# A change to a kernel

A Trainium2 kernel in raw Bass. Each change is traced through the code before it is run; then its result is given, and at the end why.

## The inputs

From the reference program:

~~~python
kernel_name = 'mk_recurrent_d2_jaxref_r8_3ac51d'
~~~

The reference program's inputs, by name, type and shape:

~~~text
L0_attn_x: float32 [8, 512, 128]
L0_attn_W: float32 [128, 384]
L0_attn_b: float32 [384]
L0_ffn_ln_g: float32 [128]
L0_ffn_ln_b: float32 [128]
L0_ffn_aw1: float32 [128, 512]
L0_ffn_ab1: float32 [512]
L0_ffn_aw2: float32 [512, 128]
L0_ffn_ab2: float32 [128]
L0_ffn_gate_w: float32 [128, 6]
L0_ffn_gate_b: float32 [6]
L0_ffn_ew1: float32 [6, 128, 256]
L0_ffn_eb1: float32 [6, 256]
L0_ffn_ew2: float32 [6, 256, 128]
L0_ffn_eb2: float32 [6, 128]
L0_ffn_gens: float32 [4, 128, 128]
L0_ffn_gc_w: float32 [256, 1]
L0_ffn_gc_b: float32 [1]
L1_attn_Mq: float32 [128, 512]
L1_attn_Mk: float32 [128, 512]
L1_attn_Mv: float32 [128, 128]
L1_ffn_Wg: float32 [128, 8]
L1_ffn_bg: float32 [8]
L1_ffn_W1: float32 [8, 128, 512]
L1_ffn_b1: float32 [8, 512]
L1_ffn_W2: float32 [8, 512, 128]
L1_ffn_b2: float32 [8, 128]
~~~

## The kernel

This version passes the check below. Parts that the changes do not touch are left out, as marked.

~~~python
import itertools
from contextlib import ExitStack
import concourse.bass as bass
from concourse import mybir
F32 = mybir.dt.float32
F32R = mybir.dt.float32r
ALU = mybir.AluOpType
ACT = mybir.ActivationFunctionType
AX = mybir.AxisListType
P = 128
EPS = 1e-5
BIG = 3.0e38
TAYLOR = 12
SQUARE = 4
def recurrent_d2_kernel(nc, x, W, b, ln_g, ln_b, aw1, ab1, aw2, ab2, gate_w, gate_b, ew1, eb1, ew2, eb2,
                        gens, gc_w, gc_b, Mq, Mk, Mv, Wg, bg, W1, b1, W2, b2, out):
    B, T, D = x.shape
    TT = T // P
    NT = B * TT
    AC = aw1.shape[1] // P
    E0, H0 = ew1.shape[0], ew1.shape[2]
    EC = H0 // P
    E1, H1 = W1.shape[0], W1.shape[2]
    HC = H1 // P
    G = gens.shape[0]
    HEADS = 8
    KS = Mq.shape[1] // HEADS
    HT = T // HEADS
    VD = D // HEADS
# ... lines 30 to 34 left out
    ROW_B1 = ROW_EB1 + E0 * EC
    ROWS = ROW_B1 + E1 * HC
    with ExitStack() as ctx:
# ... lines 38 to 42 left out
        def sem(name):
            return ctx.enter_context(nc.semaphore(name))
        x_all = sb("x_all", [P, NT, D])
        ident = sb("ident", [P, P])
        cols = sb("cols", [P, ROWS])
        mq, mk = (sb(n, [P, HEADS * KS]) for n in ("mq", "mk"))
        mv = sb("mv", [P, D])
        wg = sb("wg", [P, E1])
        bg_c = sb("bg_c", [E1, 1])
        w_1 = sb("w_1", [P, E1, H1])
        xn_all = sb("xn_all", [P, NT, D])
        xn2T = sb("xn2T", [P, B * T])
        oh_all = sb("oh_all", [P, NT, E1])
        w_2 = sb("w_2", [P, E1 * HC, D])
        b2_sb = sb("b2_sb", [E1, D])
        rev = sb("rev", [P, TT, E1])
        half_neg = sb("half_neg", [P, NT])
        s_all = sbe("s_all", [P, NT, D])
# ... lines 61 to 86 left out
        bn = sbe("bn", [P, NT, 6])
        mv_st = sbe("mv_st", [P, NT, 2])
        ve = sbe("ve", [P, NT])
        rs1 = sbe("rs1", [P, NT])
        rs2 = sbe("rs2", [P, NT])
# ... lines 92 to 94 left out
        psum = [banks[:, i, :] for i in range(8)]
# ... lines 96 to 100 left out
        col = lambda i: cols[:, i:i + 1]
        batch = lambda t, n, i: t[:, bass.ds(i * n, n)]
# ... lines 103 to 116 left out
        def _(sp):
# ... lines 118 to 128 left out
            sp.dma_start(rows[ROW_B1:ROWS, :], b1.rearrange("e (c p) -> (e c) p", p=P)).then_inc(ld_w, 16)
# ... lines 130 to 148 left out
            sp.dma_start(w_1[:, :, :], W1.rearrange("e d h -> d e h")).then_inc(ld_late, 16)
# ... lines 150 to 152 left out
        def _(pool):
            pool.memset(ident[:, :], 0.0).then_inc(cst, 1)
            pool.memset(cmask[:, :], 0.0).then_inc(cst, 1)
            pool.memset(half_neg[:, :], -0.5).then_inc(cst, 1)
            for e in range(E1):
                pool.memset(rev[:, :, e:e + 1], float(E1 - e)).then_inc(cst, 1)
# ... lines 159 to 162 left out
            pool.wait_ge(cst, 6 + E1)
            pool.affine_select(out=ident[:, :], in_=ident[:, :], compare_op=ALU.not_equal, fill=1.0,
# ... lines 165 to 169 left out
            def step(ins):
                ins.then_inc(st_pool, 1)
# ... lines 172 to 174 left out
            step(pool.tensor_scalar(ve[:, :], var, EPS, None, ALU.add))
            step(pool.tensor_tensor(rs1[:, :], ve[:, :], half_neg[:, :], ALU.pow))
            step(pool.tensor_tensor(ve[:, :], rs1[:, :], rs1[:, :], ALU.mult))
            step(pool.tensor_tensor(ve[:, :], ve[:, :], var, ALU.mult))
            step(pool.tensor_scalar(ve[:, :], ve[:, :], EPS, None, ALU.add))
            pool.tensor_tensor(rs2[:, :], ve[:, :], half_neg[:, :], ALU.pow).then_inc(st_ok, 1)
        N_CST = 8 + E1
        @blk.tensor
        def _(pe):
            pe.wait_ge(cst, N_CST)
            pe.wait_ge(ld_w, N_LD)
            pe.transpose(psum[0][:, 0:ROWS], rows[:, :], ident[0:ROWS, 0:ROWS]).then_inc(colsT, 1)
            for g in range(G):
                mm = pe.transpose(psum[1][:, g * P:(g + 1) * P], gA[:, g, :], ident[:, :])
            mm.then_inc(e_mm, 1)
            for q in range(E0 * EC // 4):
                for i in range(4):
                    mm = pe.transpose(psum[5 + q][:, i * P:(i + 1) * P], w_e2[:, 4 * q + i, :], ident[:, :])
            mm.then_inc(r_mm, 1)
            pe.transpose(psum[2][:, 0:E0], eb2_sb[:, :], ident[0:E0, 0:E0]).then_inc(r_mm, 1)
# ... lines 195 to 199 left out
        def _(dve):
# ... lines 201 to 204 left out
            dve.wait_ge(bias_ok, NT)
            for t in range(NT):
# ... lines 207 to 209 left out
            dve.tensor_copy(cols[:, :], psum[0][:, 0:ROWS]).then_inc(cols_ok, 1)
            dve.wait_ge(cols_ok, 1)
            dve.tensor_scalar(bqs[:, :], col(ROW_B), SC0, None, ALU.mult).then_inc(cols_ok, 1)
            dve.wait_ge(ld_w, N_LD)
            dve.tensor_scalar(gcb_half[:, :], gcb_bc[:, :], 0.5, None, ALU.mult).then_inc(cols_ok, 1)
            dve.wait_ge(e_mm, 1)
            dve.tensor_scalar(gAT[:, :, :], psum[1][:, :].rearrange("p (g d) -> p g d", g=G),
                              2.0 ** -SQUARE, None, ALU.mult).then_inc(cols_ok, 1)
            dve.wait_ge(cst, N_CST)
            dve.tensor_copy(gE[:, :, :], ident[:, :].unsqueeze(1).broadcast_to([P, G, D])).then_inc(cols_ok, 1)
# ... lines 220 to 267 left out
        def _(pool):
            with pool.Fori(0, LOOPS) as i:
                for par in range(2):
                    bt = 2 * i + par
                    pool.wait_ge(a_T, bt * 2 + 2)
                    for t in range(TT):
                        pool.wait_ge(a_xs, bt * TT + t + 1)
                        pool.tensor_tensor(xh[par][:, t, :], xs[par][:, t, :],
                                           rs2[:, bass.ds(bt * TT + t, 1)].broadcast_to([P, D]), ALU.mult)\
                            .then_inc(a_xh, 1)
                    pool.tensor_copy(xn_all[:, bass.ds(bt * TT, TT), :], xs[par][:, :, :]).then_inc(a_keep, 1)
# ... lines 279 to 291 left out
        def _(pe):
            pe.wait_ge(r_ev, 2)
            pe.wait_ge(e_ev, 1)
            def turn_xs(bt, par):
                pe.wait_ge(a_xs, (bt + 1) * TT)
                pe.wait_ge(a_xT, bt + 1)
                for t in range(TT):
                    mm = pe.transpose(psum[0][:, t * P:(t + 1) * P], xs[par][:, t, :], ident[:, :])
                mm.then_inc(a_T, 1)
            def turn_xh(bt, par):
                pe.wait_ge(a_xh, (bt + 1) * TT)
                pe.wait_ge(a_x2T, bt + 1)
                for t in range(TT):
                    mm = pe.transpose(psum[1][:, t * P:(t + 1) * P], xh[par][:, t, :], ident[:, :])
                mm.then_inc(a_T, 1)
            def exp_round(r, bank):
                if not isinstance(r, int) or r < TURNED:
# ... lines 309 to 312 left out
                elif r == TURNED:
                    pe.wait_ge(e_ev, e_done(r))
                    for g in range(G):
                        mm = pe.transpose(psum[bank][:, g * P:(g + 1) * P], gE[:, g, :], ident[:, :])
                elif r < SQUARED + SQUARE:
# ... lines 318 to 333 left out
            def batch(bt, par, more, rounds):
                def after(i):
                    for r in rounds.get(i, []):
# ... lines 337 to 339 left out
                        elif more:
# ... lines 341 to 359 left out
                def turn(t):
                    pe.wait_ge(a_p, bt * TT + t + 3)
                    pe.wait_ge(a_pTs, bt * TT + t + 1)
                    for c in range(t + 1):
                        mm = pe.transpose(psum[6][:, c * P:(c + 1) * P], pr[t % 2][:, c * P:(c + 1) * P],
                                          ident[:, :])
# ... lines 366 to 377 left out
                if more:
                    pe.wait_ge(e_ev, e_done(rounds[1][0] + 1) if isinstance(bt, int) else rounds[1][0] + 2)
# ... lines 380 to 409 left out
        def _(act):
            act.sem_inc(a_xT, 1)
            act.sem_inc(a_q, 2)
            act.sem_inc(a_p, 2)
# ... lines 414 to 418 left out
            def batch(bt, par, more, rounds):
                act.wait_ge(a_qkv, bt * 3 + 1)
                act.activation(qT[par][:, :], psum[2][:, :], ACT.Identity, bias=bqs[:, 0:1], scale=SC0)\
                    .then_inc(a_q, 1)
                act.wait_ge(a_qkv, bt * 3 + 2)
                act.activation(kT[par][:, :], psum[3][:, :], ACT.Identity, bias=col(ROW_B + 1), scale=1.0)\
                    .then_inc(a_q, 1)
                for t in range(TT):
# ... lines 427 to 429 left out
                    act.activation(pr[t % 2][:, 0:(t + 1) * P], psum[4 + t % 2][:, 0:(t + 1) * P], ACT.Exp,
                                   bias=nm0[:, t % 2:t % 2 + 1], scale=1.0,
# ... lines 432 to 436 left out
        def _(dve):
            dve.sem_inc(a_T, 4)
            dve.sem_inc(a_x2T, 1)
            dve.sem_inc(a_v, 1)
            dve.sem_inc(a_pT, 2)
            dve.sem_inc(a_rz, 2)
            dve.sem_inc(a_pTs, 1)
            dve.sem_inc(a_os, 2)
            dve.wait_ge(st_ok, 1)
            groups = lambda a: a.rearrange("p (g d) -> p g d", g=G)
            def norm(bt, par):
                dve.wait_ge(a_T, bt * 2 + 1)
                dve.wait_ge(a_keep, bt + 1)
                for t in range(TT):
                    g = bt * TT + t
                    dve.tensor_scalar(xs[par][:, t, :], x_all[:, bass.ds(g, 1), :].rearrange("p a d -> p (a d)"),
                                      mv_st[:, bass.ds(g, 1), 0], rs1[:, bass.ds(g, 1)],
                                      ALU.subtract, ALU.mult).then_inc(a_xs, 1)
            def store_x2T(bt):
                dve.wait_ge(a_T, bt * 2 + 2 + 4)
                dve.tensor_scalar(xn2T[:, bass.ds(bt * T, T)], psum[1][:, :], col(ROW_G), col(ROW_LB),
                                  ALU.mult, ALU.add).then_inc(a_x2T, 1)
            def store_round(r, bank):
                dve.wait_ge(e_mm, r + 2)
                if not isinstance(r, int) or r < TURNED:
                    dve.scalar_tensor_tensor(gE[:, :, :], groups(psum[bank][:, :]), coef[:, bass.ds(r, 1)],
                                             ident[:, :].unsqueeze(1).broadcast_to([P, G, D]),
                                             ALU.mult, ALU.add).then_inc(e_ev, 1)
                elif r == TURNED:
                    dve.tensor_copy(gET[:, :, :], groups(psum[bank][:, :])).then_inc(e_ev, 1)
                elif r < SQUARED + SQUARE:
# ... lines 468 to 474 left out
            def batch(bt, par, more, rounds):
# ... lines 476 to 482 left out
                dve.tensor_tensor(va[par][:, :, :], psum[2][:, :].rearrange("p (t d) -> p t d", t=TT),
                                  bv_bc[:, :].unsqueeze(1).broadcast_to([P, TT, D]), ALU.add).then_inc(a_v, 1)
                def top(t):
                    s = psum[4 + t % 2]
                    dve.wait_ge(a_s, bt * TT + t + 1)
                    dve.tensor_tensor(s[:, t * P:(t + 1) * P], s[:, t * P:(t + 1) * P], cmask[:, :],
                                      ALU.add).then_inc(a_dm, 1)
# ... lines 490 to 499 left out
                def store_values(t):
                    dve.wait_ge(a_rz, bt * TT + t + 3)
                    dve.wait_ge(a_o, bt * TT + t + 3)
                    dve.tensor_scalar(s_all[:, bass.ds(bt * TT + t, 1), :].rearrange("p a d -> p (a d)"),
                                      psum[VBANK[t % 2]][:, 0:P], rz0[:, t % 2:t % 2 + 1], None,
                                      ALU.mult).then_inc(a_os, 1)
# ... lines 506 to 532 left out
        def _(sp):
            sp.sem_inc(a_keep, 2)
            sp.sem_inc(a_o, 2)
# ... lines 536 to 542 left out
        wT = sbe("wT", [E1, T])
# ... lines 544 to 579 left out
        sc3, tie3 = (sbe(n, [P, TT, E1]) for n in ("sc3", "tie3"))
# ... lines 581 to 584 left out
        def _(pool):
            pool.wait_ge(ld_late, N_LATE)
            pool.tensor_scalar(mq[:, :], mq[:, :], SC1, None, ALU.mult).then_inc(mq_ok, 1)
            with pool.Fori(0, B) as bt:
# ... lines 589 to 591 left out
                pool.tensor_copy(xn_all[:, bass.ds(bt * TT, TT), :], xs3[:, :, :]).then_inc(f_k3, 1)
        @blk.tensor
        def _(pe):
# ... lines 595 to 598 left out
            def next_T(bt):
                pe.wait_ge(f_xs3, bt + 1)
                pe.wait_ge(f_ba, bt + 2)
                for t in range(TT):
                    mm = pe.transpose(psum[7][:, t * P:(t + 1) * P], xs3[:, t, :], ident[:, :])
                mm.then_inc(f_T3, 1)
            def next_scores(bt):
                pe.wait_ge(f_Ts3, bt + 1)
                pe.matmul(psum[7][0:E1, :], wg[:, :], xn2T[:, bass.ds(bt * T, T)], start=True, stop=True)\
                  .then_inc(f_lg3, 1)
            def next_turn(bt):
                pe.wait_ge(f_lgs3, bt + 1)
                for t in range(TT):
                    mm = pe.transpose(psum[7][:, t * P:(t + 1) * P], lgT3[:, t * P:(t + 1) * P], ident[:, :])
                mm.then_inc(f_lg3, 1)
            def batch_products(bt, follow):
                xb = xn2T[:, bass.ds(bt * T, T)]
# ... lines 616 to 643 left out
                for n in range(CH):
# ... lines 645 to 647 left out
                    if n == 1:
                        pe.wait_ge(f_lgs, bt + 1)
                        for t in range(TT):
                            mm = pe.transpose(psum[7][:, t * P:(t + 1) * P], lgT[:, t * P:(t + 1) * P], ident[:, :])
                        mm.then_inc(f_lg, 1)
                    if n == 7:
                        pe.wait_ge(f_w, bt + 1)
                        for t in range(TT):
                            mm = pe.transpose(psum[7][0:E0, t * P:(t + 1) * P], wf[:, t, :], ident[:, :])
# ... lines 657 to 674 left out
        def _(act):
            act.sem_inc(f_h, NU)
            act.wait_ge(cols_ok, 3)
            def round_x(bt):
                act.wait_ge(f_up, bt * CH)
                act.activation(xb_hi[:, :], xn2T[:, bass.ds(bt * T, T)], ACT.Copy).then_inc(f_xh, 1)
# ... lines 681 to 683 left out
            def gate_tanh(bt):
                act.wait_ge(f_gz, bt + 1)
                act.activation(gt[:, :], gz[:, :], ACT.Tanh, bias=gcb_half[:, 0:1], scale=0.5).then_inc(f_gt, 1)
            def silu_tanh(bt):
                act.wait_ge(f_r, bt + 1)
                act.activation(tanh_r[:, :, :], ta[:, :, :], ACT.Tanh, scale=0.5).then_inc(f_tr, 1)
            def next_store(bt):
                act.wait_ge(f_T3, bt + 2)
                act.activation(xn2T[:, bass.ds(bt * T, T)], psum[7][:, :], ACT.Copy).then_inc(f_Ts3, 1)
            def chunks(bt, follow, more=True):
                for n in range(CH):
                    act.wait_ge(f_up, bt * CH + n + 1)
                    act.wait_ge(f_dn, bt * CH + n + 1)
                    act.activation(hid[n % NU][:, :], psum[n % NU][:, :], ACT.Gelu,
                                   bias=col((ROW_AB1 if n < AC else ROW_EB1 - AC) + n), scale=1.0).then_inc(f_h, 1)
                    if n == 3 and follow:
                        gate_tanh(bt - 1)
                    if n == 4:
                        act.wait_ge(f_dm, bt + 1)
                        act.activation(th[:, :], dm[:, :], ACT.Tanh, scale=0.5).then_inc(f_th, 1)
# ... lines 704 to 717 left out
        def _(dve):
            dve.sem_inc(f_dn, NU)
            dve.sem_inc(f_T3, 1)
            dve.sem_inc(f_k3, 1)
            dve.sem_inc(f_ab, 1)
            dve.sem_inc(f_ba, 1)
            dve.sem_inc(f_ea, 2)
            dve.sem_inc(f_s3, 2)
            dve.wait_ge(a_keep, B + 2)
            b3 = lambda a: a.unsqueeze(2).broadcast_to([P, TT, E0])
            FOLLOW = TT + 1 + 2 + 2 + 4
            def chain(base):
                k = [0]
                def step(ins, last=False):
                    ins.then_inc(f_c, 1)
# ... lines 733 to 735 left out
            def gate_mix(bt, step):
                dve.wait_ge(f_gt, bt + 1)
                step(dve.tensor_scalar(gt[:, :], gt[:, :], 0.5, 0.5, ALU.mult, ALU.add))
                for t in range(TT):
                    step(dve.scalar_tensor_tensor(ta[:, t, :], tb[:, t, :], gt[:, t:t + 1], abel[:, t, :],
                                                  ALU.mult, ALU.add))
                dve.tensor_tensor(ta[:, :, :], ta[:, :, :], xn_all[:, bass.ds(bt * TT, TT), :], ALU.add)\
                   .then_inc(f_r, 1)
            def finish(bt, step):
                dve.wait_ge(f_tr, bt + 1)
                step(dve.scalar_tensor_tensor(ta[:, :, :], tanh_r[:, :, :], 1.0, ta[:, :, :], ALU.add, ALU.mult))
                step(dve.scalar_tensor_tensor(ta[:, :, :], ta[:, :, :], 0.5, s_all[:, bass.ds(bt * TT, TT), :],
                                              ALU.mult, ALU.mult))
                xb = x_all[:, bass.ds(bt * TT, TT), :]
                dve.tensor_tensor(xb, xb, ta[:, :, :], ALU.add).then_inc(f_x1, 1)
            def next_stats(bt, step):
                dve.wait_ge(f_x1, bt + 1)
                xt = lambda t: x_all[:, bass.ds(bt * TT + t, 1), :].rearrange("p a d -> p (a d)")
                dve.memset(ve3[:, 0:TT // 2], EPS)
                for t in range(TT):
                    ins = dve.bn_stats(bn3[:, t, :], xt(t))
                step(ins)
                dve.memset(ve3[:, TT // 2:TT], EPS)
                for t in range(TT):
                    ins = dve.bn_aggr(mv3[:, t, :], bn3[:, t, :])
                step(ins)
                dve.tensor_tensor(ve3[:, :], ve3[:, :], mv3[:, :, 1], ALU.add).then_inc(f_v3, 1)
            def next_norm(bt):
                xt = lambda t: x_all[:, bass.ds(bt * TT + t, 1), :].rearrange("p a d -> p (a d)")
# ... lines 765 to 767 left out
                for t in range(TT):
                    ins = dve.tensor_scalar(xs3[:, t, :], xt(t), mv3[:, t, 0:1], r3[:, t:t + 1],
                                            ALU.subtract, ALU.mult)
                ins.then_inc(f_xs3, 1)
            def next_scores(bt):
                dve.wait_ge(f_lg3, bt * 2 + 1)
                dve.tensor_scalar(lgT3[0:E1, :], psum[7][0:E1, :], bg_c[:, 0:1], None, ALU.add).then_inc(f_lgs3, 1)
            def next_route(bt, step):
                d3 = lambda a: a.unsqueeze(2).broadcast_to([P, TT, E1])
                dve.wait_ge(f_lg3, bt * 2 + 2)
                dve.tensor_copy(sc3[:, :, :], psum[7][:, :].rearrange("p (t q) -> p t q", t=TT)[:, :, 0:E1])\
# ... lines 779 to 782 left out
                step(dve.tensor_tensor(tie3[:, :, :], tie3[:, :, :], rev[:, :, :], ALU.mult))
                step(dve.tensor_reduce(mt3[:, :], tie3[:, :, :], AX.X, ALU.max))
                dve.tensor_tensor(oh_all[:, bass.ds(bt * TT, TT), :], tie3[:, :, :], d3(mt3[:, :]), ALU.is_equal)\
                   .then_inc(f_oh3, 1)
            def rest_of_x(bt):
                dve.wait_ge(f_xh, bt + 1)
                dve.tensor_tensor(xb_lo[:, :], xn2T[:, bass.ds(bt * T, T)], xb_hi[:, :].bitcast(F32),
                                  ALU.subtract).then_inc(f_xl, 1)
            rest_of_x(0)
            def batch_steps(bt, base, follow, more=True):
                step, k = chain(base)
                dve.wait_ge(f_lg, bt * 2 + 1)
                dve.tensor_scalar(lgT[0:E0, :], psum[7][0:E0, :], gate_bc[:, 0:1], None, ALU.add).then_inc(f_lgs, 1)
                dve.wait_ge(f_lg, bt * 2 + 2)
                step(dve.tensor_copy(lg0[:, :, :], psum[7][:, :].rearrange("p (t q) -> p t q", t=TT)[:, :, 0:E0]))
                def best(scores, m, oh):
                    step(dve.tensor_reduce(m[:, :], scores, AX.X, ALU.max))
                    step(dve.tensor_tensor(tie[:, :, :], scores, b3(m[:, :]), ALU.is_equal))
                    step(dve.tensor_tensor(tie[:, :, :], tie[:, :, :], rev[:, :, 0:E0], ALU.mult))
# ... lines 802 to 804 left out
                step(dve.scalar_tensor_tensor(lg0[:, :, :], oh1[:, :, :], -BIG, lg0[:, :, :], ALU.mult, ALU.add))
# ... lines 806 to 810 left out
                step(dve.tensor_scalar(w2t[:, :], th[:, :], 0.5, 0.5, ALU.mult, ALU.add))
                step(dve.tensor_scalar(w1t[:, :], th[:, :], -0.5, 0.5, ALU.mult, ALU.add))
                step(dve.tensor_tensor(oh1[:, :, :], oh1[:, :, :], b3(w1t[:, :]), ALU.mult))
                step(dve.tensor_tensor(oh2[:, :, :], oh2[:, :, :], b3(w2t[:, :]), ALU.mult))
                dve.tensor_tensor(wf[:, :, :], oh1[:, :, :], oh2[:, :, :], ALU.add).then_inc(f_w, 1)
                if follow:
                    finish(bt - 1, step)
                def take_expert(e):
# ... lines 819 to 821 left out
                    for t in range(TT):
                        y = psum[5 + e % 2][:, t * P:(t + 1) * P]
                        if e:
                            ins = dve.scalar_tensor_tensor(acc[:, t, :], y, wf[:, t, e:e + 1], acc[:, t, :],
                                                           ALU.mult, ALU.add)
                        else:
                            ins = dve.tensor_scalar(acc[:, t, :], y, wf[:, t, 0:1], None, ALU.mult)
                    ins.then_inc(f_ea, 1)
# ... lines 830 to 838 left out
                dve.tensor_tensor(abel[:, :, :], psum[4][:, :].rearrange("p (t d) -> p t d", t=TT),
                                  ab2_bc[:, :].unsqueeze(1).broadcast_to([P, TT, D]), ALU.add).then_inc(f_ab, 1)
# ... lines 841 to 843 left out
                dve.tensor_tensor(acc[:, :, :], acc[:, :, :], psum[7][:, :].rearrange("p (t d) -> p t d", t=TT),
                                  ALU.add).then_inc(f_ba, 1)
# ... lines 846 to 857 left out
                step(dve.tensor_tensor(ta[:, :, :], abel[:, :, :],
                                       gc_bc[:, 0:1, :].broadcast_to([P, TT, D]), ALU.mult))
                step(dve.tensor_tensor(tb[:, :, :], acc[:, :, :],
                                       gc_bc[:, 1:2, :].broadcast_to([P, TT, D]), ALU.mult))
                step(dve.tensor_tensor(ta[:, :, :], ta[:, :, :], tb[:, :, :], ALU.add))
                step(dve.tensor_tensor(tb[:, :, :], acc[:, :, :], abel[:, :, :], ALU.subtract))
                dve.tensor_reduce(gz[:, :], ta[:, :, :], AX.X, ALU.add).then_inc(f_gz, 1)
# ... lines 865 to 878 left out
        NB = NT + E1 - 1
        x_sorted = nc.dram_tensor("x_sorted", [NB * P, D], F32).ap()
        y_sorted = nc.dram_tensor("y_sorted", [NB * P, D], F32).ap()
        b2_bc = sb("b2_bc", [P, E1, D])
# ... lines 883 to 885 left out
        thr = sb("thr", [P, NT])
        blk_no = sb("blk_no", [P, NB])
        cnt = sb("cnt", [P, E1])
        nblk, end, beg = (sb(n, [P, E1]) for n in ("nblk", "end", "beg"))
        slot_f = sb("slot_f", [P, NT])
        slot = sb("slot", [P, NT], mybir.dt.uint32)
        ex_f = sb("ex_f", [P, NB])
        ex = sb("ex", [P, NB], mybir.dt.int32)
# ... lines 894 to 900 left out
        t_sc = sem("t_sc")
        ST = HEADS * TT
        SH = ST // 2
        HH = HEADS // 2
        TH = T // 2
        IT = HH * TT
        GEN = IT // 2
        LAG = 3
        SLOTS = 4
        PB = 2 * SLOTS
        qk = [sb(f"qk{i}", [P, 2, HH, HEADS, HT]) for i in range(2)]
        vt = [sb(f"vt{i}", [P, TT, HEADS, VD]) for i in range(2)]
        oT = sb("oT", [P, T])
        pb = [sb(f"pb{i}", [P, T]) for i in range(PB)]
        view = lambda i, a, n: pb[i][:, a * n * E1:(a + 1) * n * E1]
        run, off = (view(PB - 1, a, NT).rearrange("p (e t) -> p e t", e=E1) for a in range(2))
        gtk, reset = (view(PB - 2, a, NT).rearrange("p (e t) -> p e t", e=E1) for a in range(2))
        leb = view(PB - 3, 0, NB).rearrange("p (k e) -> p k e", e=E1)
        vs = [sb(f"vs{i}", [P, 2, D]) for i in range(SLOTS)]
        nmx, zz, rz = (sb(n, [P, PB]) for n in ("nmx", "zz", "rz"))
        s1 = sb("s1", [P, NT, D])
# ... lines 922 to 928 stand in the diff
        n_mx = sem("n_mx")
        n_e = sem("n_e")
        n_rz = sem("n_rz")
        n_vs = sem("n_vs")
        n_av = sem("n_av")
        n_oT = sem("n_oT")
        mb_full = sem("mb_full")
        mb_free = sem("mb_free")
        m_ld = [sem(f"m_ld{i}") for i in range(2)]
# ... lines 938 to 945 stand in the diff
        m_st = [sem(f"m_st{i}") for i in range(2)]
        g_sl = sem("g_sl")
        g_y = sem("g_y")
        g_th = sem("g_th")
        g_c = sem("g_c")
        g_o = sem("g_o")
        g_st = sem("g_st")
        PROJ, VAL, TURN = range(3)
        MIXED = {1: (PROJ, 0), 3: (PROJ, 1), 4: (TURN, 0), 5: (PROJ, 2), 6: (VAL, 0), 7: (PROJ, 3), 9: (PROJ, 4),
# ... lines 955 to 958 left out
                  if not (what == TURN and num == 0 and bt == 0) and not (what != TURN and bt == B - 1)}
        LAST_USE = next(uses)
        mixed_bank = lambda u: psum[4 + u % 2] if u < FIRST_USES else psum[6]
        values_in = lambda bt: 1 if bt == 0 else use_no[bt - 1, 6] + 1
        pairs_in = lambda bt: FIRST_USES if bt == 0 else use_no[bt - 1, 15] + 1
        turn_use = lambda g: LAST_USE if g == 2 * B - 1 else use_no[(g // 2, 12) if g % 2 == 0 else (g // 2 + 1, 4)]
        score_banks = lambda k: 2 * (k % 3)
        PLAIN, SUMS = range(2)
        BEFORE = 2
# ... lines 968 to 977 stand in the diff
            make(LOAD, 1, 1)
            for i in range(4):
                step(i, i % 2)
            with eng.Fori(2, NB // 2 - 1) as half:
                for par in range(2):
                    step(half * 2 + par, par)
            for i in range(NB // 2 * 2 - 2, NB + DN):
                step(i, i % 2)
        def layer1(eng, body, make=None, enter=None, leave=None):
            for bt in range(BEFORE):
                body(bt, PLAIN, False)
            if make:
                eng.wait_ge(t_ex, 1)
                if enter:
                    enter()
                blocks(eng, make)
                if leave:
                    leave()
            for bt in range(BEFORE, B):
                body(bt, SUMS if bt >= B // 2 else PLAIN, bt == B - 1)
        @blk.gpsimd
        def _(pool):
# ... lines 1000 to 1005 left out
            pool.iota(thr[:, :], pattern=[[P, NT]], base=0, channel_multiplier=0,
                      allow_small_or_imprecise_dtypes=True).then_inc(t_cst, 1)
            pool.iota(blk_no[:, :], pattern=[[1, NB]], base=0, channel_multiplier=0,
# ... lines 1009 to 1013 left out
            def sum_up(k, part):
                rows = bass.ds(k * TT, TT)
                if part == 0:
                    pool.wait_ge(g_th, k * 2 + 2)
                    pool.wait_ge(g_st, k * 16 + 16)
                    pool.tensor_tensor(ob[:, :, :], th3[:, :, :], yg[:, :, :], ALU.mult).then_inc(g_c, 1)
                elif part == 1:
                    pool.wait_ge(mb_free, turn_use(k * 2 + 1) + 1)
                    pool.wait_ge(g_c, k * 2 + 1)
                    pool.tensor_tensor(ob[:, :, :], ob[:, :, :], s1[:, rows, :], ALU.mult).then_inc(g_c, 1)
                else:
                    pool.wait_ge(g_c, k * 2 + 2)
                    pool.tensor_tensor(ob[:, :, :], ob[:, :, :], x_all[:, rows, :], ALU.add).then_inc(g_o, 1)
            def body(bt, kind, last):
                for n in range(ST):
                    if isinstance(bt, int) and bt < BEFORE:
                        if bt == 0 and n == 0:
                            pool.wait_ge(t_slot, 1)
                            pool.wait_ge(t_z, 1 + 16)
                        now = bt * ST + n
                        for g in range(min(now * 3 // 4, NT), min((now + 1) * 3 // 4, NT)):
                            pool.indirect_dma_start(
                                out=x_sorted, out_offset=bass.IndirectOffsetOnAxis(ap=slot[:, g:g + 1], axis=0),
                                in_=xn_all[:, g, :], in_offset=None).then_inc(t_sc, 16)
                    if kind == SUMS and n in (2, ST // 2 + 2):
                        pool.wait_ge(g_sl, (bt - 4) * 2 + n // (ST // 2) + 1)
                    if n % 2 == 0:
                        k = bt * IT + n // 2
                        s = k % SLOTS
                        if n == 0:
                            pool.wait_ge(mb_free, values_in(bt))
                        pool.wait_ge(n_rz, k + 1)
                        pool.wait_ge(n_av, k + 1)
                        pool.tensor_tensor(vs[s][:, :, :],
                                           vt[bt % 2][:, n // 2 % TT, :, :].rearrange("p j d -> p (j d)")
                                           .unsqueeze(1).broadcast_to([P, 2, D]),
                                           rz[:, 2 * s:2 * s + 2].unsqueeze(2).broadcast_to([P, 2, D]),
                                           ALU.mult).then_inc(n_vs, 1)
                    if kind == SUMS and n in (0, ST // 2):
                        k = (bt - 4) * 2 + n // (ST // 2)
                        if n == 0:
                            for par in range(2):
                                pool.wait_ge(m_st[par], 16 * ((NB + 1 - par) // 2) + 16)
                        pool.wait_ge(g_o, k + 1)
                        pool.tensor_copy(slot_b[:, :], slot[:, bass.ds(k * TT, TT)]).then_inc(g_sl, 1)
                    t = n % SH - GATHER_AT[0]
                    if kind == SUMS and 0 <= t < TT:
                        pool.indirect_dma_start(
                            out=yg[:, t, :], out_offset=None, in_=y_sorted,
# ... lines 1063 to 1069 stand in the diff
        def _(pe):
            pe.wait_ge(t_cst, 6)
            pe.wait_ge(f_s3, B + 2)
            pe.wait_ge(f_oh3, B)
            for i, w in enumerate((tri, ones)):
                mm = pe.matmul(psum[7][:, i * E1 * NT:(i + 1) * E1 * NT], w[:, :], oh_all[:, :, :].rearrange("p t e -> p e t"),
                               start=True, stop=True)
            mm.then_inc(t_mm, 1)
            def project(bank, g, bt):
# ... lines 1079 to 1089 left out
            def turn_heads(bank, g):
                pe.wait_ge(n_oT, g + 3)
                for h in range(HH):
                    mm = pe.transpose(bank[:, h * P:(h + 1) * P], oT[:, h * P:(h + 1) * P], ident[:, :])
                mm.then_inc(mb_full, 1)
            def value(k):
                i = k % IT
                pe.wait_ge(n_vs, k + 1 + SLOTS)
# ... lines 1098 to 1100 left out
                for ab in range(2):
                    at = (ab * 2 + i // TT % 2) * P
                    for c in range(TT):
                        mm = pe.matmul(bank[c * 2 * VD:(c + 1) * 2 * VD, at:at + P],
                                       vs[k % SLOTS][:, ab, c * 2 * VD:(c + 1) * 2 * VD],
                                       pb[k % SLOTS * 2 + ab][:, c * P:(c + 1) * P],
                                       start=(i % GEN == 0 and ab == 0), stop=(i % TT == TT - 1), skip_group_check=True)
                mm.then_inc(n_av, 1)
            def score(k):
                bt, i = k // IT, k % IT
# ... lines 1111 to 1113 left out
                if i == 0:
                    pe.wait_ge(mb_free, pairs_in(bt))
# ... lines 1116 to 1123 left out
            for g in range(HEADS):
                if g:
                    pe.wait_ge(mb_free, g)
                project(mixed_bank(1 + g), g, 0)
            def body(bt, kind, last):
                for i in range(IT):
                    k = bt * IT + i
# ... lines 1131 to 1133 left out
                    if (bt, i) in use_no:
                        u = use_no[bt, i]
                        what, num = MIXED[i]
                        pe.wait_ge(mb_free, u)
                        if what == PROJ:
                            project(mixed_bank(u), num, bt + 1)
                        elif what == VAL:
                            v_part(mixed_bank(u), bt + 1)
                        else:
# ... lines 1143 to 1170 stand in the diff
                                       w_2[:, bass.ds(e * HC + c, 1), :].rearrange("p a d -> p (a d)"),
                                       start=(c == 0), stop=(c == HC - 1))
                    mm.then_inc(m_dn, 1)
            def enter():
                pe.wait_ge(mb_free, pairs_in(BEFORE))
                pe.wait_ge(n_e, 2 * BEFORE * IT + 4)
            def leave():
                pe.wait_ge(m_y, NB + 2)
            layer1(pe, body, make, enter, leave)
            for k in range(B * IT - LAG, B * IT):
                value(k)
            pe.wait_ge(mb_free, LAST_USE)
            turn_heads(mixed_bank(LAST_USE), B * 2 - 1)
        @blk.scalar
        def _(act):
            act.sem_inc(n_e, 4)
# ... lines 1187 to 1192 stand in the diff
            def take_values(g):
                act.wait_ge(n_av, SLOTS + (g + 1) * GEN)
                if g:
                    act.wait_ge(mb_full, turn_use(g - 1) + 1)
                act.activation(oT[:, :], psum[7][:, :], ACT.Copy).then_inc(n_oT, 1)
            def body(bt, kind, last):
                def tanh_y(k):
                    act.wait_ge(g_y, (k + 1) * 16 * TT)
                    act.wait_ge(g_o, k + 1)
                    act.activation(th3[:, :, :], yg[:, :, :], ACT.Tanh, scale=0.5).then_inc(g_th, 1)
                    act.wait_ge(g_th, k * 2 + 1)
                    act.activation(th3[:, :, :], th3[:, :, :], ACT.Copy, bias=0.5, scale=0.5).then_inc(g_th, 1)
                for i in range(IT):
                    k = bt * IT + i
                    s = k % SLOTS * 2
# ... lines 1208 to 1212 left out
                    act.wait_ge(n_av, k + 1)
                    for ab in range(2):
                        act.activation(pb[s + ab][:, :], psum[score_banks(k) + ab], ACT.Exp,
                                       bias=nmx[:, s + ab:s + ab + 1], scale=1.0,
                                       accum_out=zz[:, s + ab:s + ab + 1]).then_inc(n_e, 1)
                    if kind == SUMS and i in SUM_AT:
                        tanh_y((bt - 4) * 2 + i // GEN)
            def make(stage, k, par):
                if stage == XT:
# ... lines 1222 to 1233 stand in the diff
            take_values(B * 2 - 1)
        @blk.vector
        def _(dve):
            dve.sem_inc(n_av, SLOTS)
            dve.sem_inc(g_o, 1)
            dve.wait_ge(f_dn, B * CH + NU)
            dve.wait_ge(f_k3, B + 1)
            dve.wait_ge(t_cst, 6)
            dve.wait_ge(f_oh3, B)
            made = [0]
            def then(ins):
                ins.then_inc(t_c, 1)
                made[0] += 1
                dve.wait_ge(t_c, made[0])
            per_e = lambda a: a.unsqueeze(2).broadcast_to([P, E1, NT])
            et = lambda a: a[:, :, :].rearrange("p e t -> p (e t)")
            dve.wait_ge(t_mm, 1)
            pre = psum[7][:, 0:E1 * NT]
            tot = psum[7][:, E1 * NT:2 * E1 * NT]
            def counts():
                then(dve.tensor_tensor_scan(et(run), et(reset), tot, 0.0, ALU.mult, ALU.add))
                then(dve.tensor_tensor(et(off), et(run), tot, ALU.subtract))
                then(dve.tensor_tensor(et(off), et(off), pre, ALU.add))
                then(dve.tensor_copy(cnt[:, :], run[:, :, NT - 1]))
                then(dve.tensor_tensor(gtk[:, :, :], per_e(cnt[:, :]),
                                       thr[:, :].unsqueeze(1).broadcast_to([P, E1, NT]), ALU.is_gt))
            def first_blocks():
                then(dve.tensor_reduce(nblk[:, :], gtk[:, :, :], AX.X, ALU.add))
                then(dve.tensor_tensor_scan(end[:, :], ones[:, 0:E1], nblk[:, :], 0.0, ALU.mult, ALU.add))
                then(dve.tensor_tensor(beg[:, :], end[:, :], nblk[:, :], ALU.subtract))
                then(dve.tensor_scalar(beg[:, :], beg[:, :], float(P), None, ALU.mult))
            def slots():
                then(dve.tensor_tensor(off[:, :, :], off[:, :, :], per_e(beg[:, :]), ALU.add))
                then(dve.tensor_tensor(off[:, :, :], off[:, :, :], oh_all[:, :, :].rearrange("p t e -> p e t"),
                                       ALU.mult))
                then(dve.tensor_reduce(slot_f[:, :], off[:, :, :].rearrange("p e t -> p t e"), AX.X, ALU.add))
                dve.tensor_copy(slot[:, :], slot_f[:, :]).then_inc(t_slot, 1)
            def block_experts():
                then(dve.tensor_tensor(leb[:, :, :], end[:, :].unsqueeze(1).broadcast_to([P, NB, E1]),
                                       blk_no[:, :].unsqueeze(2).broadcast_to([P, NB, E1]), ALU.is_le))
                then(dve.tensor_reduce(ex_f[:, :], leb[:, :, :], AX.X, ALU.add))
                then(dve.tensor_scalar(ex_f[:, :], ex_f[:, :], float(E1 - 1), None, ALU.min))
                dve.tensor_copy(ex[:, :], ex_f[:, :]).then_inc(t_ex, 1)
            def store_v(u, bt):
                dve.wait_ge(mb_full, u + 1)
                dve.wait_ge(n_vs, bt * IT - IT + SLOTS if bt else SLOTS)
                src = mixed_bank(u)[:, :].rearrange("p (j m r d) -> p m j r d", j=TT, m=TT, r=2)
                dst = vt[bt % 2][:, :, :, :].rearrange("p m (j e) d -> p m j e d", e=2)
                for r in range(2):
                    for e in range(2):
                        ins = dve.tensor_copy(dst[r * HT:(r + 1) * HT, :, :, e, :],
                                              src[e * HT:(e + 1) * HT, :, :, r, :])
                ins.then_inc(mb_free, 1)
            def store_pair(u, g, bt):
                dve.wait_ge(mb_full, u + 1)
                dve.tensor_copy(qk[bt % 2][:, :, :, g, :],
                                mixed_bank(u)[:, :].rearrange("p (s h k) -> p s h k", s=2, h=HH)).then_inc(mb_free, 1)
            def take_heads(u, g):
# ... lines 1292 to 1294 left out
                for half in range(2):
                    for j in range(2):
                        ins = dve.tensor_copy(tiles[half * HT:(half + 1) * HT, g % 2, :, :, j, :],
                                              src[j * HT:(j + 1) * HT, half, :, :, j, :])
                ins.then_inc(mb_free, 1)
# ... lines 1300 to 1305 left out
            def inverse(k):
                s = k % SLOTS * 2
                dve.wait_ge(n_e, 2 * k + 6)
                dve.wait_ge(n_vs, k + 1)
                dve.reciprocal(rz[:, s:s + 2], zz[:, s:s + 2]).then_inc(n_rz, 1)
            def mixed(bt, i):
                if (bt, i) in use_no:
# ... lines 1313 to 1316 left out
                    elif what == VAL:
# ... lines 1318 to 1320 left out
            def body(bt, kind, last):
                for i in range(IT):
                    k = bt * IT + i
                    s = k % SLOTS * 2
                    if i:
                        mixed(bt, i - 1)
                    if k > 1:
                        inverse(k - 2)
                    dve.wait_ge(n_s, k + 1)
                    if k > 1:
                        dve.wait_ge(n_e, 2 * k - 2)
                    dve.tensor_reduce(nmx[:, s:s + 2], banks[:, score_banks(k):score_banks(k) + 2, :], AX.X, ALU.max,
                                      negate=True).then_inc(n_mx, 1)
# ... lines 1334 to 1342 stand in the diff
                    dve.wait_ge(m_st[par], (k - par + 2) * 8)
                    dve.tensor_tensor(ys[par][:, :], psum[(5, 6)[par]][:, 0:D],
                                      b2_bc[:, bass.ds(e, 1), :].rearrange("p a d -> p (a d)"), ALU.add)\
                       .then_inc(m_y, 1)
            layer1(dve, body, make)
            for k in (B * IT - 2, B * IT - 1):
                inverse(k)
            take_heads(LAST_USE, B * 2 - 1)
        @blk.sync
        def _(sp):
            sp.sem_inc(n_vs, SLOTS)
# ... lines 1354 to 1360 stand in the diff
            sp.wait_ge(f_k3, B + 1)
            sp.wait_ge(f_s3, B + 2)
            sp.dma_start(b2_bc[:, :, :], b2.rearrange("e d -> (e d)").partition_broadcast(P)).then_inc(ld_b, 16)
            sp.wait_ge(t_z, 1)
            sp.dma_start(x_sorted.rearrange("(k p) d -> p k d", p=P), zero[:, :].unsqueeze(1).broadcast_to([P, NB, D]))\
              .then_inc(t_z, 16)
            sp.wait_ge(t_sc, 16 * NT)
            xs_v = x_sorted.rearrange("(k p) d -> p k d", p=P)
            ys_v = y_sorted.rearrange("(k p) d -> p k d", p=P)
            flat = lambda a: a.rearrange("p a d -> p (a d)")
            def make(stage, k, par):
                if stage == LOAD:
                    sp.wait_ge(m_T, k + 1)
                    sp.dma_start(xg[par][:, :], flat(xs_v[:, bass.ds(k, 1), :])).then_inc(m_ld[par], 16)
                elif stage == DN:
                    sp.wait_ge(m_y, k + 3)
                    sp.dma_start(flat(ys_v[:, bass.ds(k, 1), :]), ys[par][:, :]).then_inc(m_st[par], 16)
            blocks(sp, make)
            ov = out.rearrange("b (t p) d -> p (b t) d", p=P)
            with sp.Fori(0, B) as k:
                sp.wait_ge(g_o, k + 2)
                sp.dma_start(ov[:, bass.ds(k * TT, TT), :], ob[:, :, :]).then_inc(g_st, 16)
# ... lines 1383 to 1406 left out
~~~

## The check

Each version is built for the chip and then run in the instruction-level simulator with its race detector on. The run must end, and the outputs must be finite and agree with the reference within bounds. A version can fail by a data race, a semaphore race, a deadlock, NaN or inf, wrong values, a read of memory that it has not written, or a refusal by the build. The simulator fills memory that was never written with NaN and refuses most reads of bytes that still belong to an earlier tile.

## Change 1, to the kernel above

~~~diff
--- before.py
+++ after.py
@@ -922,7 +922,7 @@
         part = lambda a, n: xn_all[:, a:a + n, :]
         row = lambda a, n=1: part(a, n).rearrange("p a d -> p (a d)")
         xg, xgT, ys = ([row(a), row(a + 1)] for a in (0, 2, 4))
-        hs, hT = ([row(a, HC), row(a + HC, HC)] for a in (6, 6 + 2 * HC))
+        wst, hT = ([row(a, HC), row(a + HC, HC)] for a in (6, 6 + 2 * HC))
         yg, th3, ob = (part(i * TT, TT) for i in range(3))
         slot_b = sb("slot_b", [P, TT], mybir.dt.uint32)
         n_s = sem("n_s")
@@ -938,8 +938,8 @@
         m_T = sem("m_T")
         m_Ts = sem("m_Ts")
         m_up = sem("m_up")
-        m_hs = sem("m_hs")
-        m_hT = sem("m_hT")
+        m_w = sem("m_w")
+        m_h2 = sem("m_h2")
         m_h = sem("m_h")
         m_dn = sem("m_dn")
         m_y = sem("m_y")
@@ -968,10 +968,10 @@
         GATHER_AT = (3, SH + 3)
         SUM_AT = (5, GEN + 5)
         LOAD = -2
-        XT, UP, HTR, DN = range(4)
+        XT, UP, DN = range(3)
         def blocks(eng, make):
             def step(i, par):
-                for d in (LOAD, HTR, UP, XT, DN):
+                for d in (LOAD, UP, XT, DN):
                     if not isinstance(i, int) or 0 <= i - d < NB:
                         make(d, i - d, (par - d) % 2)
             make(LOAD, 0, 0)
@@ -1063,7 +1063,13 @@
                             in_offset=bass.IndirectOffsetOnAxis(ap=slot_b[:, t:t + 1], axis=0)).then_inc(g_y, 16)
                     if kind == SUMS and 0 <= n % SH - 2 * SUM_AT[0] - 1 < 3 and not (last and n > SH):
                         sum_up((bt - 4) * 2 + n // SH, n % SH - 2 * SUM_AT[0] - 1)
-            layer1(pool, body)
+            def make(stage, k, par):
+                if stage == XT:
+                    e = pool.value_load(ex[0:1, bass.ds(k, 1)], min_val=0, max_val=E1 - 1)
+                    pool.wait_ge(m_up, k + 1)
+                    pool.tensor_copy(wst[par][:, :], w_1[:, bass.ds(e, 1), :].rearrange("p a h -> p (a h)"))\
+                        .then_inc(m_w, 1)
+            layer1(pool, body, make)
             for part in range(3):
                 sum_up(B - 1, part)
         @blk.tensor
@@ -1143,28 +1149,23 @@
                             turn_heads(mixed_bank(u), bt * 2 - 1 + num)
             def expert(k):
                 return pe.value_load(ex[0:1, bass.ds(k, 1)], min_val=0, max_val=E1 - 1)
-            early_read = {}
             def make(stage, k, par):
                 if stage == XT:
                     pe.wait_ge(m_ld[par], (k - par + 2) * 8)
                     pe.transpose(psum[3][:, 0:P], xg[par][:, :], ident[:, :]).then_inc(m_T, 1)
                 elif stage == UP:
-                    e = early_read.pop(UP) if UP in early_read else expert(k)
+                    pe.wait_ge(m_w, k + 1)
                     pe.wait_ge(m_Ts, k + 1)
-                    pe.matmul(psum[(0, 1)[par]][:, :], xgT[par][:, :],
-                              w_1[:, bass.ds(e, 1), :].rearrange("p a h -> p (a h)"),
-                              start=True, stop=True).then_inc(m_up, 1)
-                elif stage == HTR:
-                    if not isinstance(k, int) or k + 1 < NB:
-                        early_read[UP] = expert(k + 1)
-                    pe.wait_ge(m_hs, k + 1)
+                    pe.wait_ge(m_h, k + 1)
+                    pe.wait_ge(m_h2, k + 1)
                     for c in range(HC):
-                        mm = pe.transpose(psum[(2, 4)[par]][:, c * P:(c + 1) * P], hs[par][:, c * P:(c + 1) * P],
-                                          ident[:, :])
-                    mm.then_inc(m_hT, 1)
+                        mm = pe.matmul(psum[(0, 1)[par]][:, c * P:(c + 1) * P], wst[par][:, c * P:(c + 1) * P],
+                                       xgT[par][:, :], start=True, stop=True)
+                    mm.then_inc(m_up, 1)
                 elif stage == DN:
                     e = expert(k)
-                    pe.wait_ge(m_h, k + 1)
+                    pe.wait_ge(m_h, k + 3)
+                    pe.wait_ge(m_h2, k + 3)
                     pe.wait_ge(m_y, k + 1)
                     for c in range(HC):
                         mm = pe.matmul(psum[(5, 6)[par]][:, 0:D], hT[par][:, c * P:(c + 1) * P],
@@ -1187,6 +1188,8 @@
             act.sem_inc(n_oT, 2)
             act.sem_inc(m_y, 2)
             act.sem_inc(m_dn, 2)
+            act.sem_inc(m_h, 2)
+            act.sem_inc(m_h2, 2)
             act.wait_ge(f_x1, B)
             act.wait_ge(f_dn, B * CH + NU)
             act.wait_ge(f_s3, B + 2)
@@ -1222,12 +1225,12 @@
                     act.wait_ge(m_T, k + 3)
                     act.wait_ge(m_up, k + 1)
                     act.activation(xgT[par][:, :], psum[3][:, 0:P], ACT.Copy).then_inc(m_Ts, 1)
-                elif stage == HTR:
+                elif stage == UP:
                     e = act.value_load(ex[0:1, bass.ds(k, 1)], min_val=0, max_val=E1 - 1)
-                    act.wait_ge(m_hT, k + 3)
+                    act.wait_ge(m_up, k + 3)
                     act.wait_ge(m_dn, k + 1)
-                    for c in range(HC):
-                        ins = act.activation(hT[par][:, c * P:(c + 1) * P], psum[(2, 4)[par]][:, c * P:(c + 1) * P],
+                    for c in range(HC // 2):
+                        ins = act.activation(hT[par][:, c * P:(c + 1) * P], psum[(0, 1)[par]][:, c * P:(c + 1) * P],
                                              ACT.Relu, bias=cols[:, bass.ds(e * HC + (ROW_B1 + c), 1)], scale=1.0)
                     ins.then_inc(m_h, 1)
             layer1(act, body, make)
@@ -1334,9 +1337,13 @@
                 mixed(bt, IT - 1)
             def make(stage, k, par):
                 if stage == UP:
+                    e = dve.value_load(ex[0:1, bass.ds(k, 1)], min_val=0, max_val=E1 - 1)
                     dve.wait_ge(m_up, k + 3)
-                    dve.wait_ge(m_hT, k + 1)
-                    dve.tensor_copy(hs[par][:, :], psum[(0, 1)[par]][:, :]).then_inc(m_hs, 1)
+                    dve.wait_ge(m_dn, k + 1)
+                    for c in range(HC // 2, HC):
+                        ins = dve.tensor_scalar(hT[par][:, c * P:(c + 1) * P], psum[(0, 1)[par]][:, c * P:(c + 1) * P],
+                                                cols[:, bass.ds(e * HC + (ROW_B1 + c), 1)], 0.0, ALU.add, ALU.max)
+                    ins.then_inc(m_h2, 1)
                 elif stage == DN:
                     e = dve.value_load(ex[0:1, bass.ds(k, 1)], min_val=0, max_val=E1 - 1)
                     dve.wait_ge(m_dn, k + 3)
@@ -1354,7 +1361,7 @@
             sp.sem_inc(g_st, 16)
             for par in range(2):
                 sp.sem_inc(m_st[par], 16)
-            for s_ in (m_T, m_up, m_hT):
+            for s_ in (m_T, m_up):
                 sp.sem_inc(s_, 2)
             sp.wait_ge(f_x1, B)
             sp.wait_ge(f_dn, B * CH + NU)
~~~

### Trace

1. Diff hunks in order.
 - 922: `hs` becomes `wst`, the same rows of `xn_all` (6 and 6+HC, HC rows each).
 - 938: semaphores `m_hs`, `m_hT` give way to `m_w`, `m_h2`.
 - 968: HTR goes; XT, UP, DN = 0, 1, 2; step order LOAD, UP, XT, DN.
 - 1063: Pool gains `make`: at XT it reads `ex`, waits on `m_up`, copies `w_1[e]` into `wst[par]`, increments `m_w`.
 - 1143: PE's UP becomes HC matmuls with `wst` stationary and `xgT` moving, into bank 0 or 1. DN waits on `m_h` and `m_h2`.
 - 1187: ACT pre-increments `m_h`, `m_h2` by 2.
 - 1222: ACT applies Relu to the first HC//2 chunks from bank 0/1 into `hT`, increments `m_h`.
 - 1334: DVE does the other chunks with add and max, increments `m_h2`.
 - 1354: SP no longer pre-increments `m_hT`.

2. Sizes. A bank holds 512 fp32 and `psum[1][:, :]` is paired with `bass.ds(bt * T, T)`, so T = 512 and TT = 4. The `(bt - 4)` indices with `bt >= B // 2` give B = 8, so NT = 32. A whole-bank `hs` copy implied HC = 4. Then `wst[0]` is `xn_all` rows 6 to 9, `wst[1]` rows 10 to 13, and `hT` rows 14 to 21. The alias adds no space.

3. Arithmetic of the new layer. `wst[par][:, c*P:(c+1)*P]` is [D, 128 hidden] and `xgT[par]` is [D, 128 tokens], so the product is [hidden, token], which is what the transposes formerly delivered. Each chunk has its own 128 columns and a single `start=True, stop=True` matmul. Later `start` flags clear bits in the bank, not data, as the Trainium skill's PSUM page states, and nothing accumulates across chunks. DVE's `ALU.add, ALU.max` with 0.0 equals Relu with bias, and the column `e * HC + (ROW_B1 + c)` matches ACT's. Values agree.

4. Step schedule. At step i the calls are LOAD(i+2), UP(i-1), XT(i), DN(i-2). In the hardware loop i starts at 4, so every index is valid. The last looped i is 2*(NB//2)-3, whose LOAD index 2*(NB//2)-1 lies below NB. The tail range ends at NB+2, so DN(NB-1) runs at i = NB+1. Parity `(par - d) % 2` equals block parity for d = -2, 0, 1 and 2.

5. Can the counts deadlock? `m_up` starts at 2 from SP. Pool at k waits k+1: met at once for k = 0 and 1; k = 2 needs 3, which is UP(0) done. UP(0) needs `m_w` 1, `m_Ts` 1, `m_h` 1 and `m_h2` 1; the last two come from ACT's presets. ACT and DVE at k wait `m_up` k+3, which is UP(k) done, and `m_dn` k+1, which is DN(k-2) done. PE issues DN(k-2) at step k and UP(k) at step k+1, so that is earlier in its queue. DN(k) waits k+3 on both halves. For k = 10 the numbers are 13 and 13, after eleven increments each on a preset of 2. No cycle appears. The DN wait needs both engines, so neither half of `hT` can be read early.

6. Pool's engine legality: `tensor_copy` is SBUF to SBUF, with no PSUM operand. `w_1` was loaded under `ld_late`, for which Pool waits at `pool.wait_ge(ld_late, N_LATE)` in an earlier phase. `ex` is covered by `eng.wait_ge(t_ex, 1)` in `layer1`, now executed by Pool too.

7. Who else uses the bytes of `wst` before the first write? They are rows 6 to 13 of `xn_all`. Pool itself issues `indirect_dma_start(out=x_sorted, ..., in_=xn_all[:, g, :], in_offset=None).then_inc(t_sc, 16)` for g = 0 to 31. With `now * 3 // 4`, g reaches 31 at now = 42, that is bt = 1, n = 10. The scatters for g = 6 to 13 read exactly the bytes of `wst`, asynchronously on DMA engines, and finish only when `t_sc` says so.

8. Does anything hold Pool's first copy until those reads end? The path is `body(0)`, `body(1)`, `wait_ge(t_ex, 1)`, then XT(0): `wait_ge(m_up, 1)` and the copy. `m_up` already stands at 2 from SP's `sp.sem_inc(s_, 2)`, which SP runs before `sp.wait_ge(t_sc, 16 * NT)`. `t_ex` comes from DVE's `block_experts`, whose shown lines wait only on `t_c`. The body waits `n_rz`, `n_av`, `mb_free` come from attention and carry no `t_sc` in the lines printed. Pool's issue order is not DMA completion: the DMA page of the Trainium skill makes the completion semaphore the ordering a kernel has.

9. The old chain, for contrast: DVE wrote `hs` after `m_up` k+3, which followed `m_Ts`, `m_T` and `m_ld`, whose DMA SP issues after `t_sc` 16*NT. That put every scatter before the first `hs` write. The new writer at k = 0 and k = 1 stands outside that chain; from k = 2 on, `m_up` ≥ 3 restores it. So `wst[0]` and `wst[1]` are each overwritten once with no order against the scatters of rows 6 to 9 and 10 to 13. Some left-out PE, ACT or DVE lines could in principle wait on `t_sc`; none printed does.

10. The other overlays: `xgT` and `hT` are written by ACT and DVE after `m_T` or `m_up` of the current block, hence after `t_sc`. `yg`, `th3` and `ob` are written after the full `m_st` counts, when every UP read of `wst` has ended.

11. PSUM bank sharing in UP: ACT reads `psum[(0, 1)[par]]` chunks 0 and 1 while DVE reads chunks 2 and 3 of the same bank. Both are released by the same `m_up` k+3 and `m_dn` k+1, and nothing orders them against each other. The PSUM page says ScalarE-read with VectorE-read on one bank and quadrant raises a collision, even on disjoint columns. This is a second unordered pair, on every block. Whether the simulator's detector counts two reads is not shown.

12. PE overwriting the bank is guarded by `m_h` and `m_h2` k+1, so block k-2 is fully evacuated by both engines. Pool overwriting `wst` is guarded by `m_up` k+1 from k = 2 on. Those close.

13. Weighing: arithmetic, schedule and counts hold. The first fault met is Pool's copy into `wst[0]`, then `wst[1]`, against scatter DMAs still entitled to read the same `xn_all` rows; no wait on `t_sc` lies between. The same-bank reads of ACT and DVE point to the same class. The forecast is a data race.

Verdict before the run: it fails with a data race (chance of passing: 8 in 100).

### Result

The version deadlocked.

~~~text
DeadlockException: Deadlock detected!
simulate(): machine quiescent with 5 timeline(s) still parked — deadlock:
  Core 0: DVE waits for PE, PE waits for PL, PL waits for DVE.
  The program has branches, so an instruction said to be still to come may never run.
  Core 0: DVE is stuck at I-7776 (EventSemaphore, just before kernel.py:1344): m_up (Sem195) is 2 and must be >= 3. PE I-4349 (Matmult, kernel.py:1162) would add 1, but comes 5 instructions after I-4344, where PE is stuck; 8 more instructions would add to it.
  Core 0: PE is stuck at I-4344 (EventSemaphore, just before kernel.py:1162): m_w (Sem196) is 0 and must be >= 1. PL I-3072 (TensorCopy, kernel.py:1070) would add 1, but comes 8 instructions after I-3056, where PL is stuck; 8 more instructions would add to it.
  Core 0: PL is stuck at I-3056 (EventSemaphore, just before kernel.py:1047): n_rz (Sem185) is 30 and must be >= 31. DVE I-8206 (Reciprocal, kernel.py:1313) would add 1, but comes 134 instructions after I-7776, where DVE is stuck; 97 more instructions would add to it.
  Core 0: ACT is stuck at I-6711 (EventSemaphore, just before kernel.py:1233): m_up (Sem195) is 2 and must be >= 3. PE I-4349 (Matmult, kernel.py:1162) would add 1, but comes 5 instructions after I-4344, where PE is stuck; 8 more instructions would add to it.
  Core 0: SP is stuck at I-8984 (DMACopy, kernel.py:1381): m_T (Sem193) is 3 and must be >= 4. PE I-4351 (Matmult, kernel.py:1155) would add 1, but comes 6 instructions after I-4344, where PE is stuck; 7 more instructions would add to it.
~~~

## Trying a fix

DVE and ACT wait for `m_up` 3, from PE's UP(0); PE waits for `m_w` 1, from Pool's new `make`; Pool waits for `n_rz` 31 inside `body`. With IT = 16 and BEFORE = 2, DVE runs k = 0 to 31 before `blocks`, but `inverse(k - 2)` reaches only 29: `n_rz` is 30. Inverses 30 and 31 stand behind the blocks. `layer1(pool, body, make)` set this off. The repair can supply both inverses before DVE's blocks, once each; their inputs need only `n_e` 68 and `n_vs` 32, both available, so Pool's body stays whole. Steps 7 to 9 show the scatter overlap: Pool must also wait for full `t_sc`. Step 11's bank sharing needs an order between the two reads, here DVE's UP behind ACT's `m_h`.

~~~diff
--- before.py
+++ after.py
@@ -1070,5 +1070,7 @@
                     pool.tensor_copy(wst[par][:, :], w_1[:, bass.ds(e, 1), :].rearrange("p a h -> p (a h)"))\
                         .then_inc(m_w, 1)
-            layer1(pool, body, make)
+            def enter():
+                pool.wait_ge(t_sc, 16 * NT)
+            layer1(pool, body, make, enter)
             for part in range(3):
                 sum_up(B - 1, part)
@@ -1328,5 +1330,5 @@
                     if i:
                         mixed(bt, i - 1)
-                    if k > 1:
+                    if k > 1 and k - BEFORE * IT not in (0, 1):
                         inverse(k - 2)
                     dve.wait_ge(n_s, k + 1)
@@ -1340,4 +1342,5 @@
                     e = dve.value_load(ex[0:1, bass.ds(k, 1)], min_val=0, max_val=E1 - 1)
                     dve.wait_ge(m_up, k + 3)
+                    dve.wait_ge(m_h, k + 3)
                     dve.wait_ge(m_dn, k + 1)
                     for c in range(HC // 2, HC):
@@ -1352,5 +1355,8 @@
                                       b2_bc[:, bass.ds(e, 1), :].rearrange("p a d -> p (a d)"), ALU.add)\
                        .then_inc(m_y, 1)
-            layer1(dve, body, make)
+            def enter():
+                for k in (BEFORE * IT - 2, BEFORE * IT - 1):
+                    inverse(k)
+            layer1(dve, body, make, enter)
             for k in (B * IT - 2, B * IT - 1):
                 inverse(k)
~~~

`n_rz` reaches 32 before the blocks. Pool's `n_av` 32 is met by value(27), while PE issues through value(28), so Pool enters. The `t_sc` wait orders all scatters before `wst`. ACT's UP(k) needs nothing from DVE's UP(k), so the `m_h` wait closes no cycle. Skipping k = 32 and 33 keeps the inverse count. The risk left is a left-out wait or a semaphore race first exposed once the blocks run. Chance of passing: 84 in 100.

The patched version passed the check.

The run confirms that the deadlock is gone; the version was not run on a chip. The patch cures the fault and keeps the change. It gives up an overlap: DVE's half of each UP now follows ACT's, and DVE enters the blocks only after `n_e` 68. No run tested the `t_sc` or `m_h` waits alone. The forecast's value(28) rests on left-out lines that place `value` in PE's body.

## Why change 1 failed

Each engine runs its stream in order, so a wait that one engine must pass before `blocks` must not need an increment that another engine's stream holds after its `blocks`, if those blocks cannot end without the waiter. The rule shows in the code. Before the change Pool called `layer1(pool, body)` without `make`: it could wait in its body while the others ran the blocks. A chip would hang likewise (not run), since the cycle consists of semaphore waits.

The trace in hindsight. Step 8 is right that the printed lines carry no `t_sc` to Pool, but it stopped short: it checked `n_rz`, `n_av` and `mb_free` only for `t_sc`, never counted them, and so assumed that Pool reaches `wait_ge(t_ex, 1)`. Step 5's "No cycle appears" counted only semaphores inside the blocks. Step 13 carried both errors on: the counts do not hold, and the first fault met is Pool's wait, not its copy into `wst[0]`. The lag could be read from the printed `if k > 1: inverse(k - 2)` and the tail `for k in (B * IT - 2, B * IT - 1): inverse(k)`.

The race of steps 7 to 9 was not reached, as Pool parks before its first copy into `wst`. It remains a missing order in the printed lines, which the patched version supplies with `pool.wait_ge(t_sc, 16 * NT)`. For step 11's shared bank it adds `dve.wait_ge(m_h, k + 3)`. No run shows either fault, though the PSUM page of the Trainium skill makes overlapping ACT and DVE reads of one bank and quadrant an error on a chip.

To carry over. When an engine is newly made to join a phase placed between software-pipelined loop bodies, count each of its waits at the last trip before that phase against what the other engines have incremented by then, lags included.
